# A change to a kernel

A Trainium2 kernel in Tile for eight cores. Each change is traced through the code before it is run; then its result is given, and at the end why.

## The inputs

From the reference program:

~~~python
kernel_name = 'mk_prb_d1_jaxref_r8_29ecdc'
_drawn_inputs = setup_float32
def setup_float32(seed: int=0):
    np.random.seed(seed)
    _w = jnp.asarray
    def _L0_attn_setup():
        import jax, jax.numpy as jnp
        import numpy as np
        B, T, C, H = (2, 256, 128, 16)
        D = C // H
        def _alibi_slopes(n_heads):
            return 2.0 ** (-(8.0 / n_heads) * jnp.arange(1, n_heads + 1, dtype=jnp.float32))
        key = jax.random.key(0)
        k1, k2, k3 = jax.random.split(key, 3)
        return {'x': jax.random.normal(k1, (B, T, C), dtype=jnp.float32), 'w_attn': jax.random.normal(k2, (C, 3 * C), dtype=jnp.float32) * 0.02, 'b_attn': jnp.zeros((3 * C,), dtype=jnp.float32), 'w_proj': jax.random.normal(k3, (C, C), dtype=jnp.float32) * 0.02, 'b_proj': jnp.zeros((C,), dtype=jnp.float32)}
    _L0_attn_in = _L0_attn_setup()
    def _L0_ffn_setup():
        import jax, jax.numpy as jnp
        import numpy as np
        E, H, I = (8, 128, 512)
        B, S = (4, 256)
        key = jax.random.key(0)
        k0, k1, k2, k3 = jax.random.split(key, 4)
        s = 0.02
        return {'hidden_states': jax.random.normal(k0, (B, S, H), dtype=jnp.float32), 'w1': jax.random.normal(k1, (E, H, I), dtype=jnp.float32) * s, 'b1': jnp.zeros((E, I), dtype=jnp.float32), 'w2': jax.random.normal(k2, (E, I, H), dtype=jnp.float32) * s, 'b2': jnp.zeros((E, H), dtype=jnp.float32), 'wr': jax.random.normal(k3, (H, E), dtype=jnp.float32) * s, 'br': jnp.zeros((E,), dtype=jnp.float32)}
    _L0_ffn_in = _L0_ffn_setup()
    _d = {'L0_attn_x': _L0_attn_in['x'], 'L0_attn_w_attn': _L0_attn_in['w_attn'], 'L0_attn_b_attn': _L0_attn_in['b_attn'], 'L0_attn_w_proj': _L0_attn_in['w_proj'], 'L0_attn_b_proj': _L0_attn_in['b_proj'], 'L0_ffn_w1': _L0_ffn_in['w1'], 'L0_ffn_b1': _L0_ffn_in['b1'], 'L0_ffn_w2': _L0_ffn_in['w2'], 'L0_ffn_b2': _L0_ffn_in['b2'], 'L0_ffn_wr': _L0_ffn_in['wr'], 'L0_ffn_br': _L0_ffn_in['br']}
    _x0 = _d['L0_attn_x']
    _d['L0_attn_x'] = jax.random.normal(jax.random.fold_in(jax.random.key(0), 1), (8, 512, 128), dtype=_x0.dtype)
    del _x0
    return _d
def setup_float32(seed=0):
    import zlib
    import numpy as np
    out = dict(_drawn_inputs(seed))
    spreads = {'L0_attn_b_attn': (0.0, 0.382),
     'L0_attn_b_proj': (0.0, 0.1),
     'L0_ffn_b1': (0.0, 0.631),
     'L0_ffn_b2': (0.0, 0.1),
     'L0_ffn_br': (0.0, 0.1)}
    factors = {'L0_attn_w_attn': 3.866}
    for name, (base, spread) in spreads.items():
        noise = np.random.default_rng([zlib.crc32(name.encode()), seed]).standard_normal(out[name].shape)
        drawn = base * np.exp(spread * noise) if base else spread * noise
        out[name] = jnp.asarray(drawn.astype(out[name].dtype))
    for name, factor in factors.items():
        out[name] = (out[name] * factor).astype(out[name].dtype)
    return out
def setup_inputs():
    return {k: jnp.asarray(v).astype(jnp.bfloat16) for k, v in setup_float32(0).items()}
~~~

## The kernel

This version passes the check below.

~~~python
import ml_dtypes
import numpy as np
import concourse.bass as bass
from concourse import mybir
from concourse.replica_groups import (
    PhysicalAddress,
    get_dma_mask_from_physical,
    logical_to_physical_core_id,
)
BF = mybir.dt.bfloat16
F16 = mybir.dt.float16
F32 = mybir.dt.float32
I32 = mybir.dt.int32
U32 = mybir.dt.uint32
AF = mybir.ActivationFunctionType
OP = mybir.AluOpType
AX = mybir.AxisListType
ET = mybir.EngineType
T, C, H, D = 512, 128, 16, 8
E, I = 8, 512
W = 64
ND = 7
NW = E + ND
S = NW * W
SC = float(1.0 / np.sqrt(8.0))
NF = 34
BIG = 1024.0
def input_shard_spec():
    return {"L0_attn_x": (("core_a", "core_b", "hbm"), None, None)}
def _bf(a):
    return np.asarray(a, dtype=np.float32).astype(ml_dtypes.bfloat16)
def _consts():
    p = np.arange(128)
    cb = np.zeros((128, 400), np.float32)
    cb[:, 0:128] = np.eye(128)
    cb[:, 128:256] = p[:, None] < p[None, :]
    cb[:, 256:384] = 1.0
    for h in range(H):
        lim = 71.0 - 32.0 * 2.0 ** (-(8.0 / H) * (h + 1))
        cb[8 * h : 8 * h + 8, 384 + h] = SC / lim
    cf = np.zeros((128, 144), np.float32)
    cf[:, 80:144] = (np.arange(8)[None, :] <= np.arange(8)[:, None]).reshape(1, 64)
    cf[:, 0:8] = p[:, None] + 128 * np.arange(8)[None, :]
    cf[:, 8:16] = np.arange(8)[None, :]
    cf[:, 16:24] = 64 * np.arange(8)[None, :]
    cf[:, 24:80] = np.tile(64.0 * (1 + np.arange(7)), 8)[None, :]
    pos = np.arange(T)
    r = np.arange(1, 16)
    feat = np.zeros((NF, T + 2), np.float32)
    feat[0, 0:T] = 1.0
    feat[1, 0:T] = pos - pos % 2
    feat[2, 0:T] = pos % 2
    feat[3:18, 0:T] = pos[None, :] // 32 == r[:, None]
    feat[18:33, 0:T] = -BIG * (pos[None, :] // 32 < r[:, None])
    feat[33, 0:T] = 1.0
    feat[0, T] = 1.0
    feat[33, T + 1] = 1.0
    aug = np.zeros((NF - 1, 2, 4, 4, 32), np.float32)
    for h in range(H):
        g, j = divmod(h, 4)
        s = 2.0 ** (-(8.0 / H) * (h + 1)) * np.sqrt(8.0)
        s1 = float(_bf(s))
        s2 = float(_bf(s - s1))
        s3 = float(_bf(s - s1 - s2))
        for i, v in enumerate((s1, s2, s3)):
            aug[0, 0, g, j, 8 + i] = v
            aug[0, 0, g, j, 11 + i] = v
            aug[1, 1, g, j, 8 + i] = 1.0
            aug[2, 1, g, j, 11 + i] = 1.0
        aug[1, 0, g, j, 14] = -1.0
        aug[0, 1, g, j, 14] = s1
        for i in range(15):
            aug[3 + i, 1, g, j, 15 + i] = 1.0
            aug[18 + i, 0, g, j, 15 + i] = 1.0
    es = np.zeros((8, 512), np.float32)
    for e in range(8):
        es[e, 64 * e : 64 * e + 64] = 1.0
    ft = np.einsum("rap,rt->pat", aug[1:, :, 0].reshape(NF - 2, 2, 128), feat[1 : NF - 1, 0:T])
    return _bf(cb), cf, _bf(feat), _bf(aug.reshape(NF - 1, 1024)), _bf(es), _bf(ft)
def kernel(tc, ins, outs):
    nc = tc.nc
    x = ins["L0_attn_x"]
    out = outs[0]
    cb_n, cf_n, feat_n, aug_n, es_n, ft_n = _consts()
    cb_d = nc.inline_tensor(cb_n, name="c_bf")
    cf_d = nc.inline_tensor(cf_n, name="c_f32")
    feat_d = nc.inline_tensor(feat_n, name="c_feat")
    aug_d = nc.inline_tensor(aug_n, name="c_aug")
    es_d = nc.inline_tensor(es_n, name="c_es")
    ft_d = nc.inline_tensor(ft_n.reshape(128, 1024), name="c_ft")
    mult, add, sub = OP.mult, OP.add, OP.subtract
    tri_of = lambda c: c[:, 80:144].rearrange("p (e i) -> p e i", i=8)
    with (
        tc.sbuf_pool(name="sb", bufs=1) as sb,
        tc.sbuf_pool(name="pp", bufs=8) as pp,
        tc.psum_pool(name="ps", bufs=1) as ps,
        tc.manual_schedule(engines={ET.PE, ET.Activation, ET.DVE}),
    ):
        def t(shape, dt, name):
            return sb.tile(shape, dt, name=name)
        def misc(shape, dt, name):
            return ps.tile(shape, dt, name=name, tag="misc", bufs=2)
        nc.scalar.preload_act_table_set("natural_log_exp_and_others")
        xs = t([128, 4, 128], BF, "xs")
        nc.sync.dma_start(out=xs[:], in_=x[0].rearrange("(p k) c -> p k c", k=4))
        cb = t([128, 400], BF, "cb")
        nc.scalar.dma_start(out=cb[:], in_=cb_d[:, :])
        wa = t([128, 384], BF, "wa")
        nc.sync.dma_start(out=wa[:], in_=ins["L0_attn_w_attn"][:, :])
        wr = t([128, 8], BF, "wr")
        nc.sync.dma_start(out=wr[:], in_=ins["L0_ffn_wr"][:, :])
        ident, ustr, ones = cb[:, 0:128], cb[:, 128:256], cb[:, 256:384]
        lim = cb[:, 384:400]
        wu = t([128, 512], BF, "wu")
        nc.vector.memset(wu[:].bitcast(U32), 0)
        eps = t([128, 1], F32, "eps")
        nc.vector.memset(eps[:], 1e-5)
        augl = t([128, 2, 4, 4, 32], BF, "augl")
        nc.vector.memset(augl[:].rearrange("r a g j d -> r (a g j d)").bitcast(U32), 0)
        feat = t([128, T + 2], BF, "feat")
        nc.vector.memset(feat[:].bitcast(U32), 0)
        nc.scalar.dma_start(out=feat[0:NF], in_=feat_d[:, :])
        nc.scalar.dma_start(
            out=augl[0 : NF - 1].rearrange("r a g j d -> r (a g j d)"), in_=aug_d[:, :]
        )
        ba = ins["L0_attn_b_attn"]
        nc.sync.dma_start(
            out=augl[NF - 1 : NF, :, :, :, 0:8].rearrange("r a g j d -> r (a g j) d"),
            in_=ba[0:256].rearrange("(r n d) -> r n d", r=1, d=8),
        )
        wqk = t([128, 2, 4, 4, 32], BF, "wqk")
        nc.gpsimd.memset(wqk[:].rearrange("p a g j d -> p (a g j d)").bitcast(U32), 0)
        nc.gpsimd.tensor_copy(
            out=wqk[:, :, :, :, 0:8].rearrange("p a g j d -> p (a g j) d"),
            in_=wa[:, 0:256].rearrange("p (n d) -> p n d", d=8),
        )
        bcol = t([128, 3], BF, "bcol")
        nc.sync.dma_start(out=bcol[:], in_=ba[:].rearrange("(a p) -> p a", p=128))
        v = t([128, 4, 16, 32], BF, "v")
        nc.gpsimd.memset(v[:].rearrange("p k h d -> p (k h d)").bitcast(U32), 0)
        nc.gpsimd.memset(v[:].rearrange("p k h d -> p (k h) d")[:, :, 8:9], 1.0)
        cf = t([128, 144], F32, "cf")
        nc.sync.dma_start(out=cf[:], in_=cf_d[:, :])
        iop, io8, e64 = cf[:, 0:8], cf[:, 8:16], cf[:, 16:24]
        thr = cf[:, 24:80].rearrange("p (e i) -> p e i", i=7)
        ft = t([128, 2, T], BF, "ft")
        nc.sync.dma_start(out=ft[:].rearrange("p a t -> p (a t)"), in_=ft_d[:, :])
        brb = t([128, 8], BF, "brb")
        nc.gpsimd.dma_start(out=brb[:], in_=ins["L0_ffn_br"][:].partition_broadcast(128))
        wp = t([128, 128], BF, "wp")
        nc.sync.dma_start(out=wp[:], in_=ins["L0_attn_w_proj"][:, :])
        w1s = t([128, 8, 512], BF, "w1s")
        w2s = t([128, 8, 4, 128], BF, "w2s")
        nc.sync.dma_start(out=w1s[:], in_=ins["L0_ffn_w1"].rearrange("e h i -> h e i"))
        nc.sync.dma_start(
            out=w2s[:], in_=ins["L0_ffn_w2"].rearrange("e (p k) c -> p e k c", k=4)
        )
        e8 = t([128, S], BF, "e8")
        nc.gpsimd.memset(e8[:, 0:512].bitcast(U32), 0)
        nc.gpsimd.dma_start(out=e8[0:8, 0:512], in_=es_d[:, :])
        b1s = t([128, 512], BF, "b1s")
        nc.gpsimd.memset(b1s[:].bitcast(U32), 0)
        nc.gpsimd.dma_start(out=b1s[0:8, :], in_=ins["L0_ffn_b1"][:, :])
        b2s = t([128, 128], BF, "b2s")
        nc.gpsimd.memset(b2s[:].bitcast(U32), 0)
        nc.gpsimd.dma_start(out=b2s[0:8, :], in_=ins["L0_ffn_b2"][:, :])
        bpb = t([128, 128], BF, "bpb")
        nc.gpsimd.dma_start(out=bpb[:], in_=ins["L0_attn_b_proj"][:].partition_broadcast(128))
        iot = t([128, S], F16, "iot")
        nc.gpsimd.iota(
            iot[:], pattern=[[1, S]], base=0, channel_multiplier=0,
            allow_small_or_imprecise_dtypes=True,
        )
        ones16 = t([128, 128], F16, "ones16")
        nc.gpsimd.memset(ones16[:], 1.0)
        id16 = t([128, 128], F16, "id16")
        nc.gpsimd.tensor_copy(out=id16[:], in_=ident)
        xb = t([128, 4, 128], F32, "xb")
        st = t([128, 4, 6], F32, "st")
        mv = t([128, 4, 2], F32, "mv")
        for k in range(4):
            nc.vector.bn_stats(out=st[:, k, :], in_=xs[:, k, :])
            nc.vector.bn_aggr(out=mv[:, k, :], in_=st[:, k, :])
        lnv = t([128, 4], F32, "lnv")
        rstd = t([128, 4], F32, "rstd")
        def warm(n, tag="misc"):
            wu_ps = ps.tile([128, 512], F32, name="wu_ps", tag=tag, bufs=2)
            for i in range(n):
                nc.tensor.matmul(
                    wu_ps[:], lhsT=wu[:, 0:128], rhs=wu[:], start=True, stop=True
                )
        def aug_mm(dst, a, g):
            nc.tensor.matmul(
                dst, lhsT=augl[:, a, g].rearrange("r j d -> r (j d)"), rhs=feat[:, 0:T],
                start=True, stop=False,
            )
        def w_mm(dst, a, g, rhs, start):
            nc.tensor.matmul(
                dst, lhsT=wqk[:, a, g].rearrange("p j d -> p (j d)"), rhs=rhs,
                start=start, stop=True,
            )
        bc8 = [128, 4, 8]
        m8 = t([128, 4, 8], F32, "m8")
        msk = t([128, 4, 8], BF, "msk")
        gate = t([128, 4], F32, "gate")
        ge = t([128, 4], F32, "ge")
        lg = t(bc8, F32, "lg")
        ix = t(bc8, U32, "ix")
        def route_logits():
            l1 = t(bc8, F32, "l1")
            nc.vector.tensor_tensor(
                out=l1[:], in0=mv[:, :, 0:1].to_broadcast(bc8),
                in1=rt_ps[:, 4:5, :].to_broadcast(bc8), op=mult,
            )
            nc.vector.tensor_tensor(out=l1[:], in0=rt_ps[:, 0:4, :], in1=l1[:], op=sub)
            nc.vector.tensor_tensor(
                out=l1[:], in0=l1[:], in1=rstd[:].unsqueeze(2).to_broadcast(bc8), op=mult
            )
            nc.vector.tensor_tensor(
                out=lg[:], in0=l1[:], in1=brb[:].unsqueeze(1).to_broadcast(bc8), op=add
            )
        def route_max():
            for k in range(4):
                nc.vector.max(out=m8[:, k, :], in_=lg[:, k, :])
            for k in range(4):
                nc.vector.max_index(out=ix[:, k, :], in_max=m8[:, k, :], in_values=lg[:, k, :])
        def route_mask():
            ef = t([128, 4], F32, "ef")
            nc.vector.tensor_copy(out=ef[:], in_=ix[:, :, 0])
            gt = t([128, 4], F32, "gt")
            nc.vector.tensor_tensor(out=gt[:], in0=m8[:, :, 1], in1=m8[:, :, 0], op=sub)
            nc.vector.tensor_tensor(
                out=msk[:], in0=io8.unsqueeze(1).to_broadcast(bc8),
                in1=ef[:].unsqueeze(2).to_broadcast(bc8), op=OP.is_equal,
            )
            nc.scalar.activation(out=ge[:], in_=gt[:], func=AF.Exp)
        def gates():
            nc.vector.tensor_scalar(out=ge[:], in0=ge[:], scalar1=1.0, scalar2=None, op0=add)
            nc.vector.reciprocal(out=gate[:], in_=ge[:])
        babs = t([128, 2], F32, "babs")
        limb = t([128, 16], F32, "limb")
        def bias_bound():
            nc.vector.tensor_reduce(
                out=babs[:], in_=bcol[:, 0:2].unsqueeze(2), axis=AX.X, op=OP.max,
                apply_absolute_value=True,
            )
            nc.vector.tensor_scalar(
                out=limb[:], in0=lim, scalar1=babs[:, 1:2], scalar2=None, op0=mult
            )
        warm(5, "y")
        xT_ps = misc([128, 512], BF, "xT_ps")
        for k in range(4):
            nc.tensor.transpose(xT_ps[:, k * 128 : k * 128 + 128], xs[:, k, :], ident)
        nc.scalar.activation(out=lnv[:], in_=mv[:, :, 1], func=AF.Ln, bias=eps[:])
        nc.scalar.activation(out=rstd[:], in_=lnv[:], func=AF.Exp, scale=-0.5)
        xT = t([128, 512], BF, "xT")
        nc.scalar.activation(out=xT[:], in_=xT_ps[:], func=AF.Copy)
        warm(3, "y")
        rt_ps = misc([128, 5, 8], F32, "rt_ps")
        for k in range(4):
            nc.tensor.matmul(
                rt_ps[:, k, :], lhsT=xT[:, k * 128 : k * 128 + 128], rhs=wr[:],
                start=True, stop=True,
            )
        nc.tensor.matmul(rt_ps[:, 4, :], lhsT=ones, rhs=wr[:], start=True, stop=True)
        pq0 = [ps.tile([128, 512], F32, name=f"pq0{a}", tag="sc", bufs=2) for a in range(2)]
        for a in (1, 0):
            aug_mm(pq0[a][:], a, 0)
        xn = t([128, 4, 128], BF, "xn")
        xnT = t([128, 512], BF, "xnT")
        xn_v = xnT[:].rearrange("p (a k) -> p a k", k=4)
        for h in range(2):
            xnT_ps = ps.tile([128, 2, 128], BF, name="xnT_ps", tag="y" if h else "misc", bufs=2)
            for k in (2 * h, 2 * h + 1):
                nc.vector.tensor_scalar(
                    out=xn[:, k, :], in0=xs[:, k, :], scalar1=mv[:, k, 0:1],
                    scalar2=rstd[:, k : k + 1], op0=sub, op1=mult,
                )
                nc.tensor.transpose(xnT_ps[:, k % 2, :], xn[:, k, :], ident)
            dst, src = xn_v[:, :, 2 * h : 2 * h + 2], xnT_ps[:].rearrange("p k a -> p a k")
            if h == 0:
                nc.scalar.activation(out=dst, in_=src, func=AF.Copy)
            else:
                route_logits()
                bias_bound()
                nc.vector.tensor_copy(out=dst, in_=src)
        route_max()
        ck = [ps.tile([128, 512], F32, name=f"ck{a}", tag="y", bufs=2) for a in range(2)]
        mx = [t([128, 1], F32, f"mx{a}") for a in range(2)]
        qk = t([128, 4, 2, 512], BF, "qk")
        for a in (1, 0):
            nc.tensor.matmul(
                ck[a][:], lhsT=wa[:, a * 128 : a * 128 + 128], rhs=xnT[:], start=True, stop=True
            )
            w_mm(pq0[a][:], a, 0, xnT[:], False)
            nc.scalar.activation(out=qk[:, 0, a], in_=pq0[a][:], func=AF.Copy)
            nc.vector.tensor_reduce(
                out=mx[a][:], in_=ck[a][:], axis=AX.X, op=OP.max, apply_absolute_value=True
            )
        bnr = t([128, 16], BF, "bnr")
        nc.vector.scalar_tensor_tensor(
            out=bnr[:], in0=lim, scalar=mx[1][:], in1=limb[:], op0=mult, op1=add
        )
        bnl = t([128, 1], BF, "bnl")
        nc.vector.tensor_tensor(out=bnl[:], in0=mx[0][:], in1=babs[:, 0:1], op=add)
        col_ps = misc([128, 2, 4, 2], F32, "col_ps")
        for i in range(2):
            for g in range(4):
                for a in range(2):
                    nc.tensor.matmul(
                        col_ps[:, i, g, a : a + 1],
                        lhsT=augl[:, a, g].rearrange("r j d -> r (j d)"),
                        rhs=feat[:, T + i : T + i + 1], start=True, stop=True,
                    )
        cols = t([128, 2, 4, 2], F32, "cols")
        nc.scalar.activation(out=cols[:], in_=col_ps[:], func=AF.Copy)
        route_mask()
        esc = t([128, 1], F32, "esc")
        safe = t([128, 1], F32, "safe")
        xnS = t([128, 512], BF, "xnS")
        col = t([128, 4, 2], F32, "col")
        def bound():
            bnd_ps = misc([128, 16], F32, "bnd_ps")
            nc.tensor.matmul(
                bnd_ps[:], lhsT=bnl[:].to_broadcast([128, 128]), rhs=bnr[:], start=True, stop=True
            )
            junk = t([128, 16], F32, "junk")
            nc.vector.tensor_scalar(
                out=junk[:], in0=bnd_ps[:], scalar1=1.0, scalar2=SC, op0=OP.is_le, op1=mult,
                accum_out=esc[:],
            )
            nc.vector.tensor_scalar(
                out=junk[:], in0=bnd_ps[:], scalar1=1.0, scalar2=1.0, op0=OP.is_le, op1=mult,
                accum_out=safe[:],
            )
            nc.vector.tensor_scalar(
                out=xnS[:], in0=xnT[:], scalar1=safe[:], scalar2=None, op0=mult
            )
            nc.vector.scalar_tensor_tensor(
                out=col[:], in0=cols[:, 1], scalar=safe[:], in1=cols[:, 0], op0=mult, op1=add
            )
        def values():
            vp = misc([128, 4, 128], F32, "vp")
            for k in range(4):
                nc.tensor.matmul(
                    vp[:, k, :], lhsT=xnT[:, k * 128 : k * 128 + 128], rhs=wa[:, 256:384],
                    start=True, stop=True,
                )
            nc.vector.tensor_copy(
                out=v[:, :, :, 0:8], in_=vp[:].rearrange("p k (h d) -> p k h d", d=8)
            )
        def project(g):
            for a in range(2):
                pq = misc([128, 512], F32, "pq")
                w_mm(pq[:], a, g, xnT[:] if a else xnS[:], True)
                nc.vector.scalar_tensor_tensor(
                    out=qk[:, g, a], in0=pq[:], scalar=col[:, g, a : a + 1], in1=ft[:, a],
                    op0=add, op1=add,
                )
        def proj_bias():
            bv_ps = misc([128, 128], F32, "bv_ps")
            nc.tensor.matmul(
                bv_ps[:], lhsT=bcol[:, 2:3].to_broadcast([128, 128]), rhs=wp[:],
                start=True, stop=True,
            )
            bvb = t([128, 128], F32, "bvb")
            nc.vector.tensor_tensor(out=bvb[:], in0=bv_ps[:], in1=bpb[:], op=add)
            nc.gpsimd.tensor_tensor(
                out=xb[:], in0=xs[:], in1=bvb[:].unsqueeze(1).to_broadcast([128, 4, 128]), op=add
            )
        dl = t([128, 8], F32, "dl")
        ewr = t([128, 7], F32, "ewr")
        slot = t([128, 4], F32, "slot")
        w1d = t([128, ND, 512], BF, "w1d")
        w2d = t([128, ND, 512], BF, "w2d")
        rkt = t([128, 5, 8], F32, "rkt")
        def ranks():
            rk = misc([128, 5, 8], F32, "rk")
            nc.tensor.matmul(
                rk[:, 0:4, :], lhsT=ustr, rhs=msk[:], start=True, stop=False, skip_group_check=True
            )
            for k in range(4):
                nc.tensor.matmul(
                    rk[:, k + 1 : 5, :], lhsT=ones,
                    rhs=msk[:, k : k + 1, :].to_broadcast([128, 4 - k, 8]),
                    start=False, stop=(k == 3), skip_group_check=True,
                )
            nc.vector.tensor_copy(out=rkt[:], in_=rk[:])
        def windows():
            cmp = t([128, 8, 7], F32, "cmp")
            nc.vector.tensor_tensor(
                out=cmp[:], in0=rkt[:, 4, :].unsqueeze(2).to_broadcast([128, 8, 7]), in1=thr,
                op=OP.is_gt,
            )
            wend = t([128, 8], F32, "wend")
            ext = t([128, 8], F32, "ext")
            nc.vector.tensor_reduce(out=ext[:], in_=cmp[:], axis=AX.X, op=add)
            cum = t([128, 8, 8], F32, "cum")
            nc.vector.tensor_tensor(
                out=cum[:], in0=ext[:].unsqueeze(1).to_broadcast([128, 8, 8]), in1=tri_of(cf),
                op=mult,
            )
            nc.vector.tensor_reduce(out=wend[:], in_=cum[:], axis=AX.X, op=add)
            ew = t([128, 7, 8], F32, "ew")
            nc.vector.tensor_tensor(
                out=ew[:], in0=wend[:].unsqueeze(1).to_broadcast([128, 7, 8]),
                in1=io8[:, 0:7].unsqueeze(2).to_broadcast([128, 7, 8]), op=OP.is_le,
            )
            nc.vector.tensor_reduce(out=ewr[:], in_=ew[:], axis=AX.X, op=add)
            nc.vector.tensor_scalar(
                out=ewr[:], in0=ewr[:], scalar1=7.0, scalar2=None, op0=OP.min
            )
            ewi = t([128, 7], I32, "ewi")
            nc.vector.tensor_copy(out=ewi[:], in_=ewr[:])
            _, regs = nc.values_load_multi_w_load_instructions(
                ewi[0:1, :], engines=[ET.SP], min_val=0, max_val=7,
                skip_runtime_bounds_check_because="clamped to 0..7 above",
            )
            for w in range(ND):
                nc.sync.dma_start(
                    out=w1d[:, w, :],
                    in_=ins["L0_ffn_w1"][bass.ds(regs[w], 1), :, :].rearrange("e h i -> h (e i)"),
                )
                nc.sync.dma_start(
                    out=w2d[:, w, :],
                    in_=ins["L0_ffn_w2"][bass.ds(regs[w], 1), :, :].rearrange(
                        "e (p k) c -> p (e k c)", k=4
                    ),
                )
            nc.vector.tensor_tensor(out=dl[:], in0=wend[:], in1=ext[:], op=sub)
            nc.vector.tensor_scalar(
                out=dl[:], in0=dl[:], scalar1=64.0, scalar2=448.0, op0=mult, op1=add
            )
            nc.vector.tensor_tensor(out=dl[:], in0=dl[:], in1=e64, op=sub)
            sel = t(bc8, F32, "sel")
            nc.vector.tensor_scalar(
                out=sel[:], in0=rkt[:, 0:4, :], scalar1=64.0, scalar2=None, op0=OP.is_ge
            )
            nc.vector.tensor_tensor(
                out=sel[:], in0=sel[:], in1=dl[:].unsqueeze(1).to_broadcast(bc8), op=mult
            )
            nc.vector.tensor_tensor(
                out=sel[:], in0=sel[:], in1=e64.unsqueeze(1).to_broadcast(bc8), op=add
            )
            nc.vector.tensor_tensor(out=sel[:], in0=rkt[:, 0:4, :], in1=sel[:], op=add)
            nc.vector.tensor_tensor(out=sel[:], in0=sel[:], in1=msk[:], op=mult)
            nc.vector.tensor_reduce(out=slot[:], in_=sel[:], axis=AX.X, op=add)
        def dyn_onehot():
            nc.vector.tensor_scalar(
                out=e8[:, 512:S].rearrange("e (w s) -> e w s", s=64),
                in0=ewr[:].unsqueeze(2).to_broadcast([128, 7, 64]),
                scalar1=iop[:, 0:1], scalar2=None, op0=OP.is_equal,
            )
        pm = t([128, 4, S], BF, "pm")
        dg = t([128, 4, 128], F16, "dg")
        slb = t([128, 512], F16, "slb")
        ptm = t([128, 8, 512], BF, "ptm")
        xg = t([128, S], BF, "xg")
        mT = t([128, 512], BF, "mT")
        def gather_matrix(i):
            lo, hi = ((0, 512), (512, S))[i]
            for k in range(4):
                nc.vector.tensor_scalar(
                    out=pm[:, k, lo:hi], in0=iot[:, lo:hi], scalar1=slot[:, k : k + 1],
                    scalar2=None, op0=OP.is_equal,
                )
        def gather(i):
            lo, hi = ((0, 512), (512, S))[i]
            xg_ps = misc([128, 512], F32, "xg_ps")
            for k in range(4):
                nc.tensor.matmul(
                    xg_ps[:, 0 : hi - lo], lhsT=xn[:, k, :], rhs=pm[:, k, lo:hi],
                    start=(k == 0), stop=(k == 3),
                )
            nc.vector.tensor_copy(out=xg[:, lo:hi], in_=xg_ps[:, 0 : hi - lo])
        def slot_diag():
            for k in range(4):
                nc.vector.tensor_scalar(
                    out=dg[:, k, :], in0=id16[:], scalar1=slot[:, k : k + 1], scalar2=None, op0=mult
                )
        def slots_bc():
            sl_ps = misc([128, 512], F32, "sl_ps")
            nc.tensor.matmul(
                sl_ps[:], lhsT=ones16[:], rhs=dg[:].rearrange("p k c -> p (k c)"),
                start=True, stop=True,
            )
            nc.vector.tensor_copy(out=slb[:], in_=sl_ps[:])
        def scatter_matrix(js):
            for j in js:
                nc.vector.tensor_scalar(
                    out=ptm[:, j, :], in0=slb[:], scalar1=iop[:, j : j + 1], scalar2=None,
                    op0=OP.is_equal,
                )
        def mask_T():
            m_ps = misc([128, 512], BF, "m_ps")
            for k in range(4):
                nc.tensor.transpose(m_ps[0:8, k * 128 : k * 128 + 128], msk[:, k, :], ident)
            nc.vector.memset(mT[:].bitcast(U32), 0)
            nc.vector.tensor_copy(out=mT[0:8, :], in_=m_ps[0:8, :])
        hs = t([128, NW, 4, 64], BF, "hs")
        y2 = t([128, 8, 128], BF, "y2")
        def w1c(w, k):
            src = w1s[:, w, :] if w < E else w1d[:, w - E, :]
            return src[:, k::4]
        def w2c(w, k):
            return w2s[:, w, k, :] if w < E else w2d[:, w - E, k * 128 : k * 128 + 128]
        def up(h_ps, w0, nw):
            per = 512 // (nw * 64)
            for k in range(4):
                nc.tensor.matmul(
                    h_ps[:, k, 0:nw, :], lhsT=b1s[:, k::4],
                    rhs=e8[:, w0 * 64 : (w0 + nw) * 64].rearrange("e (w s) -> e w s", s=64),
                    start=(k % per == 0), stop=False, skip_group_check=True,
                )
            for w in range(w0, w0 + nw):
                for k in range(4):
                    nc.tensor.matmul(
                        h_ps[:, k, w - w0, :], lhsT=w1c(w, k), rhs=xg[:, w * 64 : w * 64 + 64],
                        start=False, stop=True, skip_group_check=True,
                    )
        def act(h_ps, w0, nw):
            nc.scalar.activation(
                out=hs[:, w0 : w0 + nw].rearrange("p w k s -> p k w s"),
                in_=h_ps[:, :, 0:nw, :], func=AF.Gelu,
            )
        def down(w0, nw, tag):
            y2p = ps.tile([128, 2, 128], F32, name="y2p", tag=tag, bufs=2)
            for w in range(w0, w0 + nw, 2):
                for k in range(4):
                    for o, ww in ((0, w), (64, w + 1)):
                        if ww < w0 + nw:
                            nc.tensor.matmul(
                                y2p[o : o + 64, (w - w0) // 2, :], lhsT=hs[:, ww, k, :],
                                rhs=w2c(ww, k), start=(k == 0), stop=(k == 3),
                                skip_group_check=True,
                            )
            j0 = w0 // 2
            if nw % 2 == 0:
                nc.vector.tensor_copy(
                    out=y2[:, j0 : j0 + nw // 2, :], in_=y2p[:, 0 : nw // 2, :]
                )
            else:
                if nw > 1:
                    nc.vector.tensor_copy(
                        out=y2[:, j0 : j0 + nw // 2, :], in_=y2p[:, 0 : nw // 2, :]
                    )
                nc.vector.tensor_copy(
                    out=y2[0:64, j0 + nw // 2, :], in_=y2p[0:64, nw // 2, :]
                )
        yt = t([128, 4, 512], BF, "yt")
        yn = t([128, 4, 4, 4, 8], BF, "yn")
        kbs_of = ((0,), (1,), (2, 3))
        def scores(u):
            g, r = divmod(u, 6)
            kbs, jp = kbs_of[r // 2], r % 2
            n = sum((4 - kb) * 128 for kb in kbs)
            s_ps = ps.tile([128, 2, 512], F32, name="s_ps", tag="sc", bufs=2)
            col = 0
            for kb in kbs:
                nn = (4 - kb) * 128
                for i in range(2):
                    o = 32 * (2 * jp + i)
                    nc.tensor.matmul(
                        s_ps[:, i, col : col + nn],
                        lhsT=qk[o : o + 30, g, 1, kb * 128 : kb * 128 + 128],
                        rhs=qk[o : o + 30, g, 0, kb * 128 : 512],
                        start=True, stop=True,
                    )
                col += nn
            if u == 0:
                bound()
            p = pp.tile([128, 2, 512], BF, name="p")
            nc.scalar.activation(
                out=p[:, :, 0:n], in_=s_ps[:, :, 0:n], func=AF.Exp,
                scale=esc[:] if g == 0 else SC,
            )
            if len(kbs) == 1:
                nc.gpsimd.affine_select(
                    out=p[:, :, 0:128], in_=p[:, :, 0:128], pattern=[[0, 2], [1, 128]],
                    compare_op=OP.is_ge, fill=0.0, base=0, channel_multiplier=-1,
                )
            else:
                for c in (0, 256):
                    nc.gpsimd.affine_select(
                        out=p[:, :, c : c + 128], in_=p[:, :, c : c + 128],
                        pattern=[[0, 2], [1, 128]],
                        compare_op=OP.is_ge, fill=0.0, base=0, channel_multiplier=-1,
                    )
            return p
        def pv(n, pts, yp):
            g, r = divmod(n, 3)
            col = 0
            for kb in kbs_of[r]:
                nn = (4 - kb) * 128
                for j in range(4):
                    nc.tensor.matmul(
                        yp[32 * j : 32 * j + 32, kb * 128 : 512],
                        lhsT=v[:, kb, 4 * g + j, :],
                        rhs=pts[j // 2][:, j % 2, col : col + nn],
                        start=(kb == 0), stop=(kb == 3), skip_group_check=True,
                    )
                col += nn
        def unload(g, yp):
            nc.vector.tensor_copy(out=yt[:, g, :], in_=yp[:])
        def normalize(g):
            yq = ps.tile([128, 4, 4, 32], BF, name="yq", tag="y" if g == 3 else "misc", bufs=2)
            for k in range(4):
                nc.tensor.transpose(
                    yq[:, k].rearrange("p j d -> p (j d)"), yt[:, g, k * 128 : k * 128 + 128], ident
                )
            rec = t([128, 4, 4, 1], F32, f"rec{g}")
            nc.vector.reciprocal(out=rec[:], in_=yq[:, :, :, 8:9])
            nc.vector.tensor_tensor(
                out=yn[:, :, g], in0=yq[:, :, :, 0:8],
                in1=rec[:].to_broadcast([128, 4, 4, 8]), op=mult,
            )
        hA = []
        def early_up(i):
            h = misc([128, 4, 2, 64], F32, "hA")
            up(h, 2 * i, 2)
            hA.append(h)
        fill = {
            (0, 1): [values, ranks, lambda: warm(3)],
            (1, 0): [lambda: project(1)],
            (1, 1): [lambda: warm(2), windows, gates],
            (2, 1): [lambda: pv_of((0, 1)), proj_bias, lambda: warm(1)],
            (3, 1): [lambda: project(2), lambda: gather_matrix(0), slot_diag],
            (4, 1): [lambda: pv_of((2, 3))],
            (5, 1): [slots_bc, lambda: gather(0), lambda: gather_matrix(1)],
            (6, 1): [lambda: pv_of((4, 5))],
            (7, 1): [lambda: project(3), lambda: normalize(0), lambda: scatter_matrix(range(0, 2))],
            (8, 1): [lambda: pv_of((6, 7)), lambda: scatter_matrix(range(2, 4))],
            (9, 1): [lambda: gather(1), lambda: normalize(1), mask_T, dyn_onehot],
            (10, 1): [lambda: pv_of((8, 9)), lambda: scatter_matrix(range(4, 8))],
            (11, 0): [lambda: early_up(0)],
            (11, 1): [lambda: normalize(2), lambda: early_up(1)],
        }
        pts, acc = {}, None
        def pv_of(ns):
            nonlocal acc
            for n in ns:
                g, r = divmod(n, 3)
                if r == 0:
                    acc = ps.tile([128, 512], F32, name="yp", tag="y", bufs=2)
                pv(n, pts.pop(n), acc)
                if r == 2:
                    unload(g, acc)
        for n in range(12):
            pair = []
            for i in range(2):
                pair.append(scores(2 * n + i))
                pts[n] = pair
                for f in fill.get((n, i), ()):
                    f()
        act(hA[0], 0, 2)
        act(hA[1], 2, 2)
        def up_act(w0, nw):
            h = ps.tile([128, 4, 4, 64], F32, name="h_ps", tag="sc", bufs=2)
            up(h, w0, nw)
            act(h, w0, nw)
        def up_act2(w0, nw, tag):
            h = ps.tile([128, 4, 2, 64], F32, name="hA", tag=tag, bufs=2)
            up(h, w0, nw)
            act(h, w0, nw)
        up_act(4, 4)
        pv_of((10, 11))
        up_act(8, 4)
        down(0, 4, "misc")
        normalize(3)
        up_act2(12, 2, "y")
        down(4, 4, "misc")
        up_act2(14, 1, "y")
        yT_ps = misc([128, 512], BF, "yT_ps")
        for k in range(4):
            nc.tensor.transpose(
                yT_ps[:, k * 128 : k * 128 + 128], yn[:, k].rearrange("p g j d -> p (g j d)"), ident
            )
        yT = t([128, 512], BF, "yT")
        nc.vector.tensor_copy(out=yT[:], in_=yT_ps[:])
        mo = ps.tile([128, 4, 128], F32, name="mo", tag="sc", bufs=2)
        for k in range(4):
            nc.tensor.matmul(
                mo[:, k, :], lhsT=mT[:, k * 128 : k * 128 + 128], rhs=b2s[:],
                start=(k == 0), stop=False, skip_group_check=True,
            )
        def scatter(js):
            for k in range(4):
                for j in js:
                    np_ = 128 if j < 7 else 64
                    nc.tensor.matmul(
                        mo[:, k, :], lhsT=ptm[0:np_, j, k * 128 : k * 128 + 128],
                        rhs=y2[0:np_, j, :], start=False, stop=(j == 7), skip_group_check=True,
                    )
        scatter((0, 1))
        down(8, 4, "misc")
        pr = ps.tile([128, 4, 128], F32, name="pr", tag="y", bufs=2)
        for k in range(4):
            nc.tensor.matmul(pr[:, k, :], lhsT=yT[:, k::4], rhs=wp[:], start=True, stop=True)
        xa = t([128, 4, 128], F32, "xa")
        nc.vector.tensor_tensor(out=xa[:], in0=pr[:], in1=xb[:], op=add)
        scatter((2, 3))
        down(12, 3, "misc")
        scatter((4, 5))
        scatter((6, 7))
        mine = t([128, 4, 128], BF, "mine")
        for k in range(4):
            nc.vector.scalar_tensor_tensor(
                out=mine[:, k, :], in0=mo[:, k, :], scalar=gate[:, k : k + 1], in1=xa[:, k, :],
                op0=mult, op1=add,
            )
        every = t([128, 8, 512], BF, "every")
        nc.gpsimd.memset(every[:].rearrange("p r f -> p (r f)").bitcast(U32), 0)
        with tc.collective(replica_groups=[list(range(8))], shared_outs=[every[:]], sems=2) as cc:
            for arm in tc.SwitchCoreId([ET.Pool]):
                base = arm.logical - arm.logical % 8
                phys = [logical_to_physical_core_id(base + r, arm.node_id_4) for r in range(8)]
                root = PhysicalAddress.from_phys(phys[0])
                rank = arm.logical % 8
                for i in range(2):
                    cc.remote_dma(
                        every[:, rank, i * 256 : i * 256 + 256],
                        mine[:, 2 * i : 2 * i + 2].rearrange("p k c -> p (k c)"),
                        remote_sem=cc.sems[i], pid=root.pnc, routing_id=root.rid,
                        dma_engine_mask=get_dma_mask_from_physical(phys[rank], phys[0]),
                    )
                if rank == 0:
                    total = sum(
                        get_dma_mask_from_physical(q, phys[0]).bit_count() for q in phys
                    )
                    for i in range(2):
                        cc.wait_inc(cc.sems[i], total, acquire=[every[:, :, i * 256 : i * 256 + 256]])
        ov = out[:, :, :].rearrange("b (p k) c -> p b (k c)", k=4)
        for i in range(2):
            nc.sync.dma_start(
                out=ov[:, :, i * 256 : i * 256 + 256], in_=every[:, :, i * 256 : i * 256 + 256]
            )
~~~

## The check

Each version is built for the chip and then run in the instruction-level simulator with its race detector on. The run must end, and the outputs must be finite and agree with the reference within bounds. A version can fail by a data race, a semaphore race, a deadlock, NaN or inf, wrong values, a read of memory that it has not written, or a refusal by the build. The simulator fills memory that was never written with NaN and refuses most reads of bytes that still belong to an earlier tile. Tile gives a tile its slot at its first write; tiles of one tag take their slots in the order in which the code first writes them, while other ready work may be reordered; a deadlock over slots is found when the kernel is built. The race detector takes semaphore waits and drains, with what follows from them, as order. Queue order serves between TensorE's matmuls and transposes, except in the row-tile case below; on another engine it does not order a compute instruction's write after an earlier compute instruction's read, whatever the distance. It also counts as data races, when nothing orders them, two engines on one PSUM bank and 32-partition quadrant, reads included; two matmuls from different row tiles of one tiling mode into one bank and quadrant; and two Pool instructions in which different Q7 cores both read or both write the same 16 partitions, the cores being counted from each operand's start partition. A wait on an engine's compute instruction covers its earlier compute instructions. Most reads of SBUF or PSUM bytes last written under another tensor's name are refused, padding included.

## Change 1, to the kernel above

~~~diff
--- before.py
+++ after.py
@@ -176,10 +176,17 @@
         id16 = t([128, 128], F16, "id16")
         nc.gpsimd.tensor_copy(out=id16[:], in_=ident)
         xb = t([128, 4, 128], F32, "xb")
+        band = t([128, 896], F32, "band")
+        nc.gpsimd.memset(band[:], 0.0)
+        nc.gpsimd.affine_select(
+            out=band[:], in_=band[:], pattern=[[-1, 896]], compare_op=OP.is_ge, fill=-1e30,
+            base=384, channel_multiplier=1,
+        )
         st = t([128, 4, 6], F32, "st")
         mv = t([128, 4, 2], F32, "mv")
         for k in range(4):
             nc.vector.bn_stats(out=st[:, k, :], in_=xs[:, k, :])
+        for k in range(4):
             nc.vector.bn_aggr(out=mv[:, k, :], in_=st[:, k, :])
         lnv = t([128, 4], F32, "lnv")
         rstd = t([128, 4], F32, "rstd")
@@ -547,6 +554,68 @@
                 nc.vector.tensor_copy(
                     out=y2[0:64, j0 + nw // 2, :], in_=y2p[0:64, nw // 2, :]
                 )
+        def load_flag():
+            flag = t([1, 1], I32, "flag")
+            nc.vector.tensor_copy(out=flag[:], in_=safe[0:1, :])
+            _, regs = nc.values_load_multi_w_load_instructions(
+                flag[:], engines=[ET.PE, ET.Activation, ET.DVE], min_val=0, max_val=1,
+                skip_runtime_bounds_check_because="the flag is 0 or 1",
+            )
+            return regs[0]
+        def exact_attention():
+            for g in range(4):
+                qe = t([128, 2, 512], BF, "qe")
+                for a in range(2):
+                    pe = ps.tile([128, 512], F32, name="pe", tag="y", bufs=2)
+                    aug_mm(pe[:], a, g)
+                    w_mm(pe[:], a, g, xnT[:], False)
+                    nc.vector.tensor_copy(out=qe[:, a], in_=pe[:])
+                for qt in range(4):
+                    n = qt * 128 + 128
+                    ye = ps.tile([128, 128], F32, name="ye", tag="y", bufs=2)
+                    for jp in range(2):
+                        se = ps.tile([128, 2, 512], F32, name="se", tag="sc", bufs=2)
+                        for i in range(2):
+                            o = 32 * (2 * jp + i)
+                            nc.tensor.matmul(
+                                se[:, i, 0:n], lhsT=qe[o : o + 15, 0, qt * 128 : n],
+                                rhs=qe[o : o + 15, 1, 0:n], start=True, stop=True,
+                            )
+                        sf = t([128, 2, 512], F32, "sf")
+                        nc.vector.scalar_tensor_tensor(
+                            out=sf[:, :, 0:n], in0=se[:, :, 0:n], scalar=SC,
+                            in1=band[:, 384 - qt * 128 : 512].unsqueeze(1).to_broadcast([128, 2, n]),
+                            op0=mult, op1=add,
+                        )
+                        top = t([128, 2], F32, "top")
+                        nc.vector.tensor_reduce(
+                            out=top[:], in_=sf[:, :, 0:n], axis=AX.X, op=OP.max
+                        )
+                        nc.vector.tensor_tensor(
+                            out=sf[:, :, 0:n], in0=sf[:, :, 0:n],
+                            in1=top[:].unsqueeze(2).to_broadcast([128, 2, n]), op=sub,
+                        )
+                        pr_e = t([128, 2, 512], BF, "pr_e")
+                        nc.scalar.activation(out=pr_e[:, :, 0:n], in_=sf[:, :, 0:n], func=AF.Exp)
+                        tr = ps.tile([128, 2, 4, 128], BF, name="tr", tag="y", bufs=2)
+                        for i in range(2):
+                            for kb in range(qt + 1):
+                                nc.tensor.transpose(
+                                    tr[:, i, kb], pr_e[:, i, kb * 128 : kb * 128 + 128], ident
+                                )
+                        te = t([128, 2, 4, 128], BF, "te")
+                        nc.vector.tensor_copy(out=te[:, :, 0 : qt + 1], in_=tr[:, :, 0 : qt + 1])
+                        for i in range(2):
+                            j = 2 * jp + i
+                            for kb in range(qt + 1):
+                                nc.tensor.matmul(
+                                    ye[32 * j : 32 * j + 32, :], lhsT=v[:, kb, 4 * g + j, :],
+                                    rhs=te[:, i, kb], start=(kb == 0), stop=(kb == qt),
+                                    skip_group_check=True,
+                                )
+                    nc.vector.tensor_copy(out=yt[:, g, qt * 128 : n], in_=ye[:])
+                if g < 3:
+                    normalize(g, "y")
         yt = t([128, 4, 512], BF, "yt")
         yn = t([128, 4, 4, 4, 8], BF, "yn")
         kbs_of = ((0,), (1,), (2, 3))
@@ -602,19 +671,20 @@
                 col += nn
         def unload(g, yp):
             nc.vector.tensor_copy(out=yt[:, g, :], in_=yp[:])
-        def normalize(g):
-            yq = ps.tile([128, 4, 4, 32], BF, name="yq", tag="y" if g == 3 else "misc", bufs=2)
+        def normalize(g, tag):
+            yq = ps.tile([128, 4, 4, 32], BF, name="yq", tag=tag, bufs=2)
             for k in range(4):
                 nc.tensor.transpose(
                     yq[:, k].rearrange("p j d -> p (j d)"), yt[:, g, k * 128 : k * 128 + 128], ident
                 )
-            rec = t([128, 4, 4, 1], F32, f"rec{g}")
+            rec = t([128, 4, 4, 1], F32, "rec")
             nc.vector.reciprocal(out=rec[:], in_=yq[:, :, :, 8:9])
             nc.vector.tensor_tensor(
                 out=yn[:, :, g], in0=yq[:, :, :, 0:8],
                 in1=rec[:].to_broadcast([128, 4, 4, 8]), op=mult,
             )
         hA = []
+        flags = []
         def early_up(i):
             h = misc([128, 4, 2, 64], F32, "hA")
             up(h, 2 * i, 2)
@@ -623,17 +693,17 @@
             (0, 1): [values, ranks, lambda: warm(3)],
             (1, 0): [lambda: project(1)],
             (1, 1): [lambda: warm(2), windows, gates],
-            (2, 1): [lambda: pv_of((0, 1)), proj_bias, lambda: warm(1)],
+            (2, 1): [lambda: pv_of((0, 1)), lambda: flags.append(load_flag()), proj_bias, lambda: warm(1)],
             (3, 1): [lambda: project(2), lambda: gather_matrix(0), slot_diag],
             (4, 1): [lambda: pv_of((2, 3))],
             (5, 1): [slots_bc, lambda: gather(0), lambda: gather_matrix(1)],
             (6, 1): [lambda: pv_of((4, 5))],
-            (7, 1): [lambda: project(3), lambda: normalize(0), lambda: scatter_matrix(range(0, 2))],
+            (7, 1): [lambda: project(3), lambda: normalize(0, "misc"), lambda: scatter_matrix(range(0, 2))],
             (8, 1): [lambda: pv_of((6, 7)), lambda: scatter_matrix(range(2, 4))],
-            (9, 1): [lambda: gather(1), lambda: normalize(1), mask_T, dyn_onehot],
+            (9, 1): [lambda: gather(1), lambda: normalize(1, "misc"), mask_T, dyn_onehot],
             (10, 1): [lambda: pv_of((8, 9)), lambda: scatter_matrix(range(4, 8))],
             (11, 0): [lambda: early_up(0)],
-            (11, 1): [lambda: normalize(2), lambda: early_up(1)],
+            (11, 1): [lambda: normalize(2, "misc"), lambda: early_up(1)],
         }
         pts, acc = {}, None
         def pv_of(ns):
@@ -652,8 +722,6 @@
                 pts[n] = pair
                 for f in fill.get((n, i), ()):
                     f()
-        act(hA[0], 0, 2)
-        act(hA[1], 2, 2)
         def up_act(w0, nw):
             h = ps.tile([128, 4, 4, 64], F32, name="h_ps", tag="sc", bufs=2)
             up(h, w0, nw)
@@ -662,11 +730,15 @@
             h = ps.tile([128, 4, 2, 64], F32, name="hA", tag=tag, bufs=2)
             up(h, w0, nw)
             act(h, w0, nw)
+        pv_of((10, 11))
+        with tc.If(flags[0] == 0):
+            exact_attention()
+        act(hA[0], 0, 2)
+        act(hA[1], 2, 2)
         up_act(4, 4)
-        pv_of((10, 11))
         up_act(8, 4)
         down(0, 4, "misc")
-        normalize(3)
+        normalize(3, "y")
         up_act2(12, 2, "y")
         down(4, 4, "misc")
         up_act2(14, 1, "y")
~~~

### Trace

1. Hunks in order.
 - `band` [128, 896] F32 is written on Pool, and the `bn_stats`/`bn_aggr` loop is split in two.
 - `load_flag` adds `flag` [1,1] I32 and a register load on PE, Activation and DVE.
 - `exact_attention` adds `qe`, `sf`, `top`, `pr_e`, `te` in `sb` (one buffer each), and `pe`, `ye`, `tr`, `yq` on tag "y" and `se` on "sc".
 - `normalize` takes a tag, and `rec0..3` become one `rec`.
 - `fill[(2,1)]` calls `load_flag`.
 - `pv_of((10, 11))` moves ahead of `act(hA[..])`, and a `tc.If(flags[0] == 0)` is placed between them.

2. `band`: the memset and the in-place select both start at partition 0, so each Q7 core rereads only its own 16 partitions, and Tile orders the pair. The select keeps 0 where 384 + p - j >= 0. For `qt`=0 the slice is 384:512, n = 128; column c is kept when c <= p. For `qt`=2 the slice is 128:512, n = 384; c <= 256 + p. For `qt`=3 it is 0:512, n = 512; c <= 384 + p. The mask is causal each time, and the width equals n.

3. The split statistics loops write all four `st[:, k, :]` before the first `bn_aggr` reads `st[:, 0, :]`. Same values, and each read keeps its Tile dependency.

4. `flag` copies `safe[0:1, :]`. Who writes `safe`? `bound()` does, with `accum_out=safe[:]`, called at `u == 0`; `load_flag` runs at (2,1), later in DVE order. The column is F32 with value 0 or 1 and converts to I32 exactly. `flags` is defined before the `fill` table runs, and `flags[0]` is read only after the 12-trip loop.

5. Which engines act inside the If? Matmuls and transposes on PE, one Exp on Activation, all the rest on DVE. No Pool instruction or DMA appears there. The loaded register covers exactly those three engines. How the builder treats the comparison on the other engines is not printed.

6. Is the branch taken with these inputs? Weights have spread 0.02 * 3.866 = 0.077, so a projected q or k has spread about 0.077 * sqrt(128) = 0.87 and a maximum near 2.8 per channel; biases add about 0.3. Eight channels give about 8 * 3.1 * 3.1 = 77, times SC = 27. The smallest limit is 71 - 32 * 0.707 = 48.4. The ratio is near 0.6, so `safe` = 1 and the branch should be skipped. Its slots and dependencies must still build.

7. Could tag "y" deadlock inside the branch? Before it, `acc` for g = 3 is filled by `pv_of((10, 11))` and released by `unload`. With two slots, first writes go: `pe` a=0 in A, `pe` a=1 in B, both copied to `qe`. Then `tr` jp=0 in A, `ye` in B (first written after `te` is copied), and `tr` jp=1 in A after the first `tr` was copied. At the next `qt`, `tr` takes A, and the new `ye` needs B, freed by `nc.vector.tensor_copy(out=yt[:, g, qt * 128 : n], in_=ye[:])`, earlier in DVE order. At the end of g the `yq` takes a freed slot. Every wait points backwards.

8. Tag "misc" is held by `hA[0]` and `hA[1]` across the branch. At (11,0) hA0 takes one slot; at (11,1) `yq` takes the other and is released by its DVE reads, then hA1 takes it. Would anything in the branch ask for "misc"? `normalize(g, "y")` and the other tiles do not. After it, `act` frees both before `down(0, 4, "misc")`. Closed by the new tag argument.

9. Tag "sc": `se` is two banks, as `s_ps` was. Score tiles are released by their Exp. `se` for jp=0 and jp=1 takes the two slots; the third waits for the DVE read into `sf`, which is earlier. Banks remain 2 + 4 + 2 = 8, as `tr` is 2 * 4 * 128 * 2 = 2048 bytes, one bank.

10. Do different row tiles meet in one bank? `qe[o : o + 15, ...]` with o = 0, 32 writes `se[:, 0]` and `se[:, 1]`, each 512 F32 = a full bank; o = 64, 96 does so in another tile. The `ye` matmuls have K = 128 and differ only by column quadrant 32j, so `start=(kb == 0)` clears only its own quadrant; the Trainium skill's PSUM page says zero regions are bank times quadrant. The j groups stay independent.

11. Unwritten reads? `sf`, `pr_e` are written over 0:n, and transposes read up to (qt+1)*128 = n. `tr` and `te` are touched for blocks 0..qt only. `qe` rows come from the full 128-row projection. For o:o+15, features 8 to 14 hold the ALiBi terms; block-mask rows 15 to 29 are left out, as `band` replaces them.

12. Legality: `scalar_tensor_tensor` has one PSUM input (`se`) and one SBUF input; the PSUM page permits one. Transposes write BF into BF with 128-wide even runs. No DVE instruction has two SBUF inputs in different quadrants.

13. Single-buffer reuse: `sf` for jp=1 waits for Exp of jp=0; `pr_e` waits for earlier transposes; `te` for earlier `ye` matmuls; all are earlier in their queues. `rec` is reused after the multiply that read it. Growth is about 14 KiB per partition. The large tiles (`w1s`, `w2s`, `qk`, `ptm`, `every` at 8 KiB each, `w1d`, `w2d`, `pm`, `hs` about 7.5, `p` 16) and the remainder come to roughly 150 KiB, far from the limit.

14. The moved `pv_of((10, 11))`: its `p` tiles come from the last scores and their Pool selects, which do not depend on `act(hA)`. `hs` windows 0 to 3 are still written before `down(0, 4)` reads them. `unload(3)` writes `yt[:, 3]` before the branch may overwrite it, and `normalize(3, "y")` reads afterwards. On the skipped path `yn` and `yt` keep the fast values.

15. No fault was found. The riskiest new access is the conditional use of "y" tiles while "misc" stays held; `normalize(g, "y")` and the ordered `ye` copy close it. What remains open is the builder's handling of the If under a manual schedule. The forecast is a pass.

Verdict before the run: it passes the check (chance of passing: 73 in 100).

### Result

The version passed the check.

## Why change 1 passed

A near version deadlocked:

~~~text
concourse.bass_interp.DeadlockException: Deadlock detected!
Tile pe_757 (needed by I-755, BassTileConditionalBlock from kernel.py::734) is waiting for a slot of tag 'misc' of pool 'ps' (bufs=2); all of that tag's slots are held by hA_699, hA_729.
If the tiles on a line above must be live at the same time, raise bufs= for their tag or give some of them another tag.
Core 0, ins I-1584, InstActivation from kernel.py::529 deadlocked waiting for instruction I-755, BassTileConditionalBlock from kernel.py::734 to start in instruction I-1584
[cut]
~~~

From that version to this one (the hunks that bear on the fault; 2 others are left out):

~~~diff
--- before.py
+++ after.py
@@ -567,5 +567,5 @@
                 qe = t([128, 2, 512], BF, "qe")
                 for a in range(2):
-                    pe = misc([128, 512], F32, "pe")
+                    pe = ps.tile([128, 512], F32, name="pe", tag="y", bufs=2)
                     aug_mm(pe[:], a, g)
                     w_mm(pe[:], a, g, xnT[:], False)
@@ -598,5 +598,5 @@
                         pr_e = t([128, 2, 512], BF, "pr_e")
                         nc.scalar.activation(out=pr_e[:, :, 0:n], in_=sf[:, :, 0:n], func=AF.Exp)
-                        tr = ps.tile([128, 2, 4, 128], BF, name="tr", tag="misc", bufs=2)
+                        tr = ps.tile([128, 2, 4, 128], BF, name="tr", tag="y", bufs=2)
                         for i in range(2):
                             for kb in range(qt + 1):
@@ -616,5 +616,5 @@
                     nc.vector.tensor_copy(out=yt[:, g, qt * 128 : n], in_=ye[:])
                 if g < 3:
-                    normalize(g)
+                    normalize(g, "y")
         yt = t([128, 4, 512], BF, "yt")
         yn = t([128, 4, 4, 4, 8], BF, "yn")
@@ -672,6 +672,6 @@
         def unload(g, yp):
             nc.vector.tensor_copy(out=yt[:, g, :], in_=yp[:])
-        def normalize(g):
-            yq = ps.tile([128, 4, 4, 32], BF, name="yq", tag="y" if g == 3 else "misc", bufs=2)
+        def normalize(g, tag):
+            yq = ps.tile([128, 4, 4, 32], BF, name="yq", tag=tag, bufs=2)
             for k in range(4):
                 nc.tensor.transpose(
~~~

The case turns on PSUM slots around `with tc.If(flags[0] == 0):`. Tile schedules an If block as one unit, and inside the kernel's `tc.manual_schedule` region it keeps its place on PE, Activation and DVE, so every slot its tiles need must become free without help from later instructions on those engines. Both "misc" slots are taken: `early_up(0)` and `early_up(1)` write two `hA` tiles, and their readers, `act(hA[0], 0, 2)` and `act(hA[1], 2, 2)`, stand after the block.

The near version drew `pe` from `misc(...)`. Its message says the pe tile waits for tag 'misc', whose slots "are held by hA_699, hA_729", while an InstActivation waits for the conditional block. That Activation is likely the `act` reader of an `hA`; the message names no tile for it. A deadlock over slots is found when the kernel is built, so the near version was not run.

Here `pe` and `tr` use tag "y", and `normalize(g, "y")` sends the branch's `yq` there as well, so the block asks for no "misc" slot. Tag "y" is free because `pv_of((10, 11))` now stands before the block and ends in `unload`. If it had stayed after, `acc` would hold one "y" slot while `ye` and the second `tr` together need two (not run). Inside the block each "y" tile's last reader comes earlier in code order than the first write that needs its slot. The rule comes from the message and the code.

On a chip. No chip run of this version is shown, and a pass in the simulator leaves that open.

The trace in hindsight. The forecast was right. Step 8 decided it: "misc" held across the branch and nothing inside asking for it; step 7 showed that "y" drains.

Step 7 says "`acc` for g = 3 is filled by `pv_of((10, 11))`". In fact g = 3 covers n = 9, 10, 11, so that tile is begun by `pv_of((8, 9))` and only finished by the moved call. The conclusion stands.

Step 13's "about 7.5" fits `pm` and `hs` (7680 bytes each); `w1d` and `w2d` are 7168 bytes.

Step 5 left the builder's comparison to unprinted behaviour, and step 15 the If under a manual schedule; the pass settles that both build and run. Step 6's estimate that the branch is skipped is not settled: no printed line shows which path ran.

To carry over. When a conditional block is placed in a Tile kernel, list per pool tag the tiles first written before it whose last reader comes after it, and check that the block asks for no slot of a tag whose slots they all hold.
